# A change to a kernel

A Trainium2 kernel in raw Bass. Each change is traced through the code before it is run; then its result is given, and at the end why.

## The inputs

From the reference program:

~~~python
kernel_name = 'mk_adaln_ffn_d1_seqx_r4_6805c0'
~~~

The reference program's inputs, by name, type and shape:

~~~text
x: float32 [128, 64, 1024]
itok_B_78_3631: int32 [128]
L0_cond_log_dt: float32 [64]
L0_cond_C: float32 [64, 64, 2]
L0_cond_log_A_real: float32 [64, 64]
L0_cond_A_imag: float32 [64, 64]
L0_cond_D: float32 [64]
L0_ffn_router_weight: float32 [64, 1024]
L0_ffn_router_bias: float32 [64]
L0_ffn_expert_bias: float32 [64, 1024]
~~~

## The kernel

This version passes the check below. Parts that the changes do not touch are left out, as marked.

~~~python
from contextlib import ExitStack
import numpy as np
import concourse.bass as bass
from concourse import mybir
F32 = mybir.dt.float32
F32R = mybir.dt.float32r
I32 = mybir.dt.int32
ALU = mybir.AluOpType
ACT = mybir.ActivationFunctionType
P = 128
B, H, L = 128, 64, 1024
N, E, TOP = 64, 64, 8
NC = L // P
HALF = NC // 2
G = H // 2
UNROLL = 4
HB = 2 * UNROLL
NI, NA = 64, L // 64
NJ = NI + 2 * NA
ROW = P + L
ROUND = 1.5 * 2.0 ** 23
ROUND18 = 1.5 * 2.0 ** 5
TWO_PI = 6.283184
LOWEST = -3.4028235e38
LN2_HI, LN2_LO = 0.693359375, -2.12194440e-4
LOG2_E = 1.4426950408889634
EXP_SERIES = (1.0 / 5040, 1.0 / 720, 1.0 / 120, 1.0 / 24, 1.0 / 6, 0.5, 1.0)
def inverse_two_pi_parts():
    x = 1.0 / (2.0 * np.pi)
    c1 = np.round(x * 2 ** 14) / 2 ** 14
    c2 = np.round((x - c1) * 2 ** 26) / 2 ** 26
    return float(c1), float(c2), float(x - c1 - c2)
def build(nc, x, x_rev, lens, modes, d_skip, router, router_bias, expert_bias, steps, offsets, l_index,
          identity, out):
    ctx = ExitStack()
    with ctx:
        def sb(name, shape, dt=F32):
            return ctx.enter_context(nc.sbuf_tensor(name, shape, dt))
        def ps(name, shape):
            return ctx.enter_context(nc.psum_tensor(name, shape, F32))
        def sem(name):
            return ctx.enter_context(nc.semaphore(name))
        filters = nc.dram_tensor("filters", [H, ROW], F32, kind="Internal").ap()
# ... lines 44 to 46 left out
        u_hi = [sb(f"u_hi{i}", [P, NC, 2, B], F32R) for i in range(2)]
        u_lo = [sb(f"u_lo{i}", [P, NC, 2, B], F32R) for i in range(2)]
        toe = [sb(f"toe{i}", [P, L]) for i in range(4)]
        toe_hi = [sb(f"toe_hi{i}", [P, L], F32R) for i in range(2)]
        toe_lo = [sb(f"toe_lo{i}", [P, L], F32R) for i in range(2)]
        zs = [sb(f"zs{i}", [P, NC, 2, B]) for i in range(4)]
        mask = sb("mask", [P, NC, B])
        len_i = sb("len_i", [P, B], I32)
        len_f = sb("len_f", [P, B])
        l_idx = sb("l_idx", [P, NC])
        rwt = sb("rwt", [P, NC, E])
        rbias = sb("rbias", [P, 1])
        ebt = sb("ebt", [P, L])
        ebt_hi = sb("ebt_hi", [P, L], F32R)
        ebt_lo = sb("ebt_lo", [P, L], F32R)
        ident = sb("ident", [P, P])
        ones = sb("ones", [P, P], F32R)
        logit_t = sb("logit_t", [P, 2 * B])
# ... lines 65 to 73 left out
        weight2 = sb("weight2", [P, 2, 2, E])
        weight_t = sb("weight_t", [P, 2 * B], F32R)
        md = sb("md", [P, 5, H])
        dsk = sb("dsk", [1, H])
        st = sb("st", [P, NJ])
        off = sb("off", [P, NJ])
        cx = sb("cx", [P, 26, H])
        qx = sb("qx", [P, 6, H])
        cb_hi = sb("cb_hi", [P, H], F32R)
        ci = sb("ci", [P, 2, H], I32)
        turn_hi = sb("turn_hi", [P, H])
        turn_lo = sb("turn_lo", [P, H])
        decay = sb("decay", [P, H])
        coef_own = sb("coef_own", [P, H])
        coef_oth = sb("coef_oth", [P, H])
        ph = sb("ph", [P, HB, NJ])
        ph_int = sb("ph_int", [P, HB, NJ])
        ph_lo = sb("ph_lo", [P, HB, NJ])
        dec = sb("dec", [P, HB, NI + NA])
# ... lines 93 to 99 left out
        zeros = sb("zeros", [H, P])
# ... lines 101 to 104 left out
        logit_p = bank_t[:, 0:256]
# ... lines 106 to 122 left out
        const_step = sem("const_step")
# ... lines 124 to 131 left out
        tab_pool = sem("tab_pool")
# ... lines 133 to 137 left out
        toe_hi_ready = sem("toe_hi_ready")
        toe_lo_ready = sem("toe_lo_ready")
        u_hi_ready = sem("u_hi_ready")
        u_lo_ready = sem("u_lo_ready")
        conv_half = sem("conv_half")
        z_half = sem("z_half")
        logits_mm = sem("logits_mm")
        logit_t_ready = sem("logit_t_ready")
        token_mm = sem("token_mm")
        halves_ready = sem("halves_ready")
        token_ready = sem("token_ready")
        max_step = sem("max_step")
        exp_done = sem("exp_done")
# ... lines 151 to 165 left out
        def run(eng, group, last):
            for g in range(UNROLL):
                group(g, 0, g)
            with eng.Fori(1, G // UNROLL - 1, 1) as it:
                for k in range(UNROLL):
                    group(it * UNROLL + k, it, k)
            for g in range(G - UNROLL, last):
                group(g, g // UNROLL, g % UNROLL)
        def bias_in(g, half):
            if isinstance(g, int) and g == G - 1 and half == 1:
                return y[0][:, :, :].rearrange("p (t q j) b -> p t q (j b)", t=2, q=2)
            return bias_p[:, :, :, :]
        def there(g):
            return 0 <= g < G if isinstance(g, int) else True
        @block.sync
        def _(sp):
            sp.dma_start(md[:, :, :], modes).then_inc(modes_loaded, 16)
            sp.dma_start(us[0][:, :, :, :], x_rev[0]).then_inc(u_loaded[0], 16)
            sp.dma_start(st[:, :], steps).then_inc(steps_loaded, 16)
            sp.dma_start(off[:, :], offsets).then_inc(steps_loaded, 16)
            sp.dma_start(dsk[:, :], d_skip).then_inc(steps_loaded, 16)
            sp.dma_start(len_i[:, :], lens).then_inc(consts_loaded, 16)
            sp.dma_start(l_idx[:, :], l_index).then_inc(consts_loaded, 16)
            sp.dma_start(rwt[:, :, :], router).then_inc(consts_loaded, 16)
            sp.dma_start(rbias[:, :], router_bias).then_inc(consts_loaded, 16)
            sp.dma_start(ebt[:, :], expert_bias).then_inc(consts_loaded, 16)
            sp.dma_start(ident[:, :], identity).then_inc(consts_loaded, 16)
            sp.dma_start(us[1][:, :, :, :], x_rev[1]).then_inc(u_loaded[1], 16)
            sp.wait_ge(zeros_made, 1)
            sp.dma_start(filters[:, 0:P], zeros[:, :]).then_inc(pad_written, 16)
            def write_filter(g):
                sp.wait_ge(k_full, g + 1)
                sp.dma_start(filters[bass.ts(g, 2), P:ROW].rearrange("s (a i) -> a s i", a=NA), k_sb[:, :, :])\
                  .then_inc(filter_written, 16)
            def load_toeplitz(g, k):
                for j in range(2):
                    slot = (2 * k + j) % 4
                    if not (isinstance(g, int) and g < 2):
                        sp.wait_ge(toe_lo_ready, 2 * g + j - 3)
                    if j == 0:
                        sp.wait_ge(filter_written, 16 * g + 16)
                    sp.dma_start(toe[slot][:, :], toeplitz[2 * g + j]).then_inc(toe_loaded[slot], 16)
            sp.wait_ge(pad_written, 16)
            write_filter(0)
            sp.wait_ge(filter_written, 16)
            for half in range(2):
                cols = slice(half * L // 2, (half + 1) * L // 2)
                sp.dma_start(toe[0][:, cols], toeplitz[0][:, cols])\
                  .then_inc(toe_loaded[0] if half else first_loaded, 16)
            sp.dma_start(toe[1][:, :], toeplitz[1]).then_inc(toe_loaded[1], 16)
            write_filter(1)
            def group(g, it, k):
                if there(g + 2):
                    sp.wait_ge(u_lo_ready, g + 1)
                    sp.dma_start(us[k % 2][:, :, :, :], x_rev[g + 2]).then_inc(u_loaded[k % 2], 16)
                if there(g + 1):
                    load_toeplitz(g + 1, k + 1)
                if there(g - 2):
                    for half in range(2):
                        if half == 1 and not there(g - 1):
                            sp.wait_ge(last_final, 1)
                        else:
                            sp.wait_ge(final, 2 * g - 3 + half)
                        cs = slice(half * HALF, (half + 1) * HALF)
                        sp.dma_start(out[g - 2].rearrange("p (c n) -> p c n", c=NC)[:, cs, :],
                                     zs[(k - 2) % 4][:, cs, :, :].rearrange("p c j b -> p c (j b)"))\
                          .then_inc(out_stored[(k - 2) % 4], 16)
                if there(g):
                    sp.dma_start(xs[k % 2][:, :, :, :], x[g]).then_inc(x_loaded[k % 2], 16)
                if there(g + 2):
                    write_filter(g + 2)
            run(sp, group, G + 2)
            for i in range(4):
                sp.wait_ge(out_stored[i], 32 * (G // 4))
        @block.gpsimd
        def _(pool):
            nc.gpsimd.memset(zeros[:, :], 0.0).then_inc(zeros_made, 1)
            nc.gpsimd.memset(ones[:, :].bitcast(F32), 1.0).then_inc(zeros_made, 1)
            def tables(nb, c0=0, c1=HB, done=tab_pool):
                n = c1 - c0
                hs = slice(c0, c1) if isinstance(nb, int) and nb == 0 else bass.ts(nb, HB)
                if not (isinstance(nb, int) and nb == 0):
                    pool.wait_ge(tab_dve, 10 * nb)
                def along_steps(a, width=NJ):
                    return a[:, hs].unsqueeze(2).broadcast_to([P, n, width])
                def for_channels(a, width=NJ):
                    return a[:, 0:width].unsqueeze(1).broadcast_to([P, n, width])
                nc.gpsimd.tensor_tensor(ph[:, c0:c1, :], along_steps(turn_hi), for_channels(st), ALU.mult)\
                  .then_inc(done, 1)
                nc.gpsimd.tensor_tensor(ph_lo[:, c0:c1, :], along_steps(turn_lo), for_channels(st), ALU.mult)\
                  .then_inc(done, 1)
                pool.wait_ge(done, 4 * nb + 1)
                nc.gpsimd.tensor_tensor(ph[:, c0:c1, :], ph[:, c0:c1, :], for_channels(off), ALU.add)\
                  .then_inc(done, 1)
                nc.gpsimd.tensor_tensor(dec[:, c0:c1, :], along_steps(decay, NI + NA), for_channels(st, NI + NA),
                                        ALU.mult).then_inc(done, 1)
            def residual(g, it, k, half):
                cs = slice(half * HALF, (half + 1) * HALF)
                pool.wait_ge(x_loaded[k % 2], 32 * it + 16 * (k // 2) + 16)
                pool.wait_ge(mixed, 2 * g + half + 1)
                nc.gpsimd.tensor_tensor(zs[k % 4][:, cs, :, :], zs[k % 4][:, cs, :, :], xs[k % 2][:, cs, :, :],
                                        ALU.add).then_inc(final, 1)
            def split_toeplitz(g, k, j):
                pool.wait_ge(toe_hi_ready, 2 * g + j + 1)
                nc.gpsimd.tensor_tensor(toe_lo[j][:, :], toe[(2 * k + j) % 4][:, :], toe_hi[j][:, :].bitcast(F32),
                                        ALU.subtract).then_inc(toe_lo_ready, 1)
            def step(n, o, a, b, op):
                if n:
                    pool.wait_ge(quotient_step, n)
                nc.gpsimd.tensor_tensor(o, a, b, op).then_inc(quotient_step, 1)
            pool.wait_ge(modes_loaded, 16)
            pool.wait_ge(exps_ready, 1)
            are, aim, c_re, c_im = cx[:, 13, :], md[:, 2, :], md[:, 3, :], md[:, 4, :]
            q = [qx[:, i, :] for i in range(6)]
# ... lines 280 to 287 left out
            step(8, q[4], q[4], q[5], ALU.add)
            pool.wait_ge(turns_ready, 1)
            pool.wait_ge(steps_loaded, 48)
            tables(0, 0, 2, head_pool)
            tables(0, 2, HB)
            pool.wait_ge(u_hi_ready, 1)
            nc.gpsimd.tensor_tensor(u_lo[0][:, :, :, :], us[0][:, :, :, :], u_hi[0][:, :, :, :].bitcast(F32),
                                    ALU.subtract).then_inc(u_lo_ready, 1)
            pool.wait_ge(toe_lo_ready, 1)
            def group(g, it, k):
                if there(g):
                    split_toeplitz(g, k, 1)
                if there(g - 2):
                    residual(g - 2, it, k - 2, 0)
                if there(g + 1):
                    split_toeplitz(g + 1, k + 1, 0)
                if there(g - 2) and there(g - 1):
                    residual(g - 2, it, k - 2, 1)
                if k == 0 and there(g + UNROLL):
                    tables(it + 1)
            run(pool, group, G + 2)
        @block.scalar
        def _(act):
            def split(g, it, k):
                act.wait_ge(u_loaded[k % 2], 32 * it + 16 * (k // 2) + 16)
                if not (isinstance(g, int) and g < 2):
                    act.wait_ge(conv_half, 4 * g - 4)
                nc.scalar.activation(u_hi[k % 2][:, :, :, :], us[k % 2][:, :, :, :], ACT.Copy)\
                  .then_inc(u_hi_ready, 1)
            def tables(nb, c0=0, c1=HB):
                act.wait_ge(tab_dve, 10 * nb + 5)
                nc.scalar.activation(sn[:, c0:c1, :], ph[:, c0:c1, :], ACT.Sin, scale=TWO_PI).then_inc(tab_act, 1)
                act.wait_ge(tab_pool, 4 * nb + 4)
                nc.scalar.activation(ex[:, c0:c1, :], dec[:, c0:c1, :], ACT.Exp).then_inc(tab_act, 1)
            def take_filter(g):
                if not (isinstance(g, int) and g == 0):
                    act.wait_ge(filter_written, 16 * g)
                act.wait_ge(filter_mm, g + 1)
                nc.scalar.activation(k_sb[:, :, :].rearrange("a j i -> a (j i)"), filter_p, ACT.Copy)\
                  .then_inc(k_copied, 1)
            def split_toeplitz(g, it, k, j):
                slot = (2 * k + j) % 4
                act.wait_ge(toe_loaded[slot], 32 * it + 16 * ((2 * k + j) // 4) + 16)
                if not (isinstance(g, int) and g == 0):
                    act.wait_ge(conv_half, 4 * g + 2 * j - 2)
                nc.scalar.activation(toe_hi[j][:, :], toe[slot][:, :], ACT.Copy).then_inc(toe_hi_ready, 1)
            act.wait_ge(const_hi, 1)
            nc.scalar.activation(cb_hi[:, :], cx[:, 0, :], ACT.Copy).then_inc(const_hi, 1)
            split(0, 0, 0)
            act.wait_ge(const_hi, 3)
            nc.scalar.activation(cx[:, 10, :], cx[:, 9, :], ACT.Sin, scale=TWO_PI).then_inc(const_hi, 1)
            nc.scalar.activation(cx[:, 11, :], cx[:, 9, :], ACT.Sin, scale=TWO_PI / 2).then_inc(const_hi, 1)
            act.wait_ge(head_pool, 4)
            nc.scalar.activation(ex[:, 0:2, :], dec[:, 0:2, :], ACT.Exp).then_inc(head_act, 1)
            act.wait_ge(head_dve, 5)
            nc.scalar.activation(sn[:, 0:2, :], ph[:, 0:2, :], ACT.Sin, scale=TWO_PI).then_inc(head_act, 1)
            take_filter(0)
            tables(0, 2)
            act.wait_ge(consts_loaded, 96)
            nc.scalar.activation(ebt_hi[:, :], ebt[:, :], ACT.Copy).then_inc(expert_hi_ready, 1)
            take_filter(1)
            for half in range(2):
                cols = slice(half * L // 2, (half + 1) * L // 2)
                act.wait_ge(toe_loaded[0] if half else first_loaded, 16)
                nc.scalar.activation(toe_hi[0][:, cols], toe[0][:, cols], ACT.Copy).then_inc(first_hi_ready, 1)
            act.wait_ge(first_hi_ready, 2)
            act.sem_inc(toe_hi_ready, 1)
            def group(g, it, k):
                if there(g - 2):
                    act.wait_ge(weight_mm, g - 1)
                    if not (isinstance(g, int) and g == 2):
                        act.wait_ge(bias_mm, 2 * (g - 2))
                    nc.scalar.activation(weight_t[:, :], weight_p, ACT.Copy).then_inc(weight_hi_ready, 1)
                if there(g):
                    split_toeplitz(g, it, k, 1)
                if there(g - 1):
                    act.wait_ge(logits_mm, g)
                    nc.scalar.activation(logit_t[:, :], logit_p, ACT.Identity, bias=rbias[:, 0:1])\
                      .then_inc(logit_t_ready, 1)
                if there(g + 1):
                    split(g + 1, it, k + 1)
                if k == 2 and there(g + UNROLL - k):
                    tables(it + 1)
                if there(g - 1):
                    act.wait_ge(token_mm, g)
                    if not (isinstance(g, int) and g == 1):
                        act.wait_ge(token_ready, g - 1)
                    nc.scalar.activation(halves[:, :, :, :].rearrange("p j t e -> p (j t e)"), token_p, ACT.Copy)\
                      .then_inc(halves_ready, 1)
                if there(g + 1):
                    split_toeplitz(g + 1, it, k + 1, 0)
                if there(g - 1):
                    act.wait_ge(max_step, 3 * g)
                    for j in range(2):
                        ins = nc.scalar.activation(escore[:, j, :], token[:, j, :], ACT.Exp,
                                                   bias=neg_max[:, j:j + 1], accum_out=esum[:, j:j + 1])
                    ins.then_inc(exp_done, 1)
                if there(g + 2):
                    take_filter(g + 2)
            run(act, group, G + 2)
        @block.vector
        def _(dve):
            steps_done = [0]
            def link(ins, behind=0):
                steps_done[0] += 1
                ins.then_inc(const_step, 1)
                dve.wait_ge(const_step, steps_done[0] - behind)
            def tt(o, a, b, op, behind=0):
                link(nc.vector.tensor_tensor(o, a, b, op), behind)
            def ts(o, a, s1, s2, op0, op1, behind=0):
                link(nc.vector.tensor_scalar(o, a, s1, s2, op0, op1), behind)
            def stt(o, a, s, b, op0, op1, behind=0):
                link(nc.vector.scalar_tensor_tensor(o, a, s, b, op0, op1), behind)
            steady = (tab_pool, tab_dve, tab_act)
            head = (head_pool, head_dve, head_act)
            def reduce_phases(nb, c0, c1, from_pool, done, from_act, steps):
                t, whole, low = (a[:, c0:c1, :] for a in (ph, ph_int, ph_lo))
                for n in steps:
                    if n == 0:
                        dve.wait_ge(from_pool, 4 * nb + 3)
                    else:
                        dve.wait_ge(done, 10 * nb + n)
                    if n in (0, 3):
                        ins = nc.vector.tensor_scalar(whole, t, ROUND, ROUND, ALU.add, ALU.subtract)
                    elif n in (1, 4):
                        ins = nc.vector.tensor_tensor(t, t, whole, ALU.subtract)
                    else:
                        ins = nc.vector.tensor_tensor(t, t, low, ALU.add)
                    ins.then_inc(done, 1)
            def make_tables(nb, c0, c1, from_pool, done, from_act):
                n = c1 - c0
                hs = slice(c0, c1) if isinstance(nb, int) and nb == 0 else bass.ts(nb, HB)
                dve.wait_ge(from_act, 2 * nb + 2)
                if not (isinstance(nb, int) and nb == 0):
                    dve.wait_ge(filter_mm, UNROLL * nb)
                nc.vector.tensor_tensor(tab_v[:, c0:c1, :], sn[:, c0:c1, 0:NI], ex[:, c0:c1, 0:NI], ALU.mult)\
                  .then_inc(done, 1)
                nc.vector.tensor_tensor(w_own[:, c0:c1, :], sn[:, c0:c1, NI:NI + NA],
                                        coef_own[:, hs].unsqueeze(2).broadcast_to([P, n, NA]), ALU.mult)\
                  .then_inc(done, 1)
                nc.vector.tensor_tensor(w_oth[:, c0:c1, :], sn[:, c0:c1, NI + NA:NJ],
                                        coef_oth[:, hs].unsqueeze(2).broadcast_to([P, n, NA]), ALU.mult)\
                  .then_inc(done, 1)
                dve.wait_ge(done, 10 * nb + 8)
                nc.vector.tensor_tensor(w_own[:, c0:c1, :], w_own[:, c0:c1, :], w_oth[:, c0:c1, :], ALU.add)\
                  .then_inc(done, 1)
                dve.wait_ge(done, 10 * nb + 9)
                nc.vector.tensor_tensor(tab_w[:, c0:c1, :], w_own[:, c0:c1, :], ex[:, c0:c1, NI:NI + NA], ALU.mult)\
                  .then_inc(done, 1)
            c = [cx[:, i, :] for i in range(26)]
            dve.wait_ge(modes_loaded, 16)
            pair_x, pair_k, pair_r, pair_q = md[:, 0:2, :], cx[:, 14:16, :], cx[:, 16:18, :], cx[:, 18:20, :]
            ts(pair_k, pair_x, LOG2_E, ROUND, ALU.mult, ALU.add)
            ts(pair_k, pair_k, ROUND, None, ALU.subtract, ALU.bypass)
            ts(pair_k, pair_k, -126.0, 127.0, ALU.max, ALU.min)
            stt(pair_r, pair_k, -LN2_HI, pair_x, ALU.mult, ALU.add)
            stt(pair_r, pair_k, -LN2_LO, pair_r, ALU.mult, ALU.add)
            ts(pair_q, pair_r, EXP_SERIES[0], None, ALU.mult, ALU.bypass)
            for term in EXP_SERIES[1:-1]:
                stt(pair_q, pair_q, term, pair_r, ALU.add, ALU.mult)
            ts(ci[:, :, :], pair_k, 127.0, 2.0 ** 23, ALU.add, ALU.mult, behind=1)
            stt(pair_q, pair_q, EXP_SERIES[-1], pair_r, ALU.add, ALU.mult)
            stt(cx[:, 12:14, :], pair_q, 1.0, ci[:, :, :].bitcast(F32), ALU.add, ALU.mult)
            dt, are, aim = cx[:, 12, :], cx[:, 13, :], md[:, 2, :]
            dve.sem_inc(exps_ready, 1)
            tt(c[0], aim, dt, ALU.mult)
            dve.sem_inc(const_hi, 1)
            stt(decay[:, :], are, -1.0, dt, ALU.mult, ALU.mult)
            c1, c2, c3 = inverse_two_pi_parts()
# ... lines 457 to 489 left out
            tt(c[8], turn_hi[:, :], turn_lo[:, :], ALU.add, behind=1)
            stt(c[18], two_k, -1.0, c[18], ALU.add, ALU.add, behind=1)
            ts(c[7], c[8], ROUND, ROUND, ALU.add, ALU.subtract)
            tt(c[9], c[8], c[7], ALU.subtract)
            dve.sem_inc(const_hi, 1)
            dve.wait_ge(quotient_step, 9)
            link(nc.vector.reciprocal(c[24], qx[:, 0, :]))
            tt(c[25], qx[:, 2, :], c[24], ALU.mult, behind=1)
            tt(c[6], qx[:, 4, :], c[24], ALU.mult, behind=1)
            reduce_phases(0, 0, 2, *head, steps=(0,))
            dve.wait_ge(const_hi, 5)
            stt(c[19], c[11], -2.0, c[11], ALU.mult, ALU.mult, behind=1)
            tt(c[21], c[17], c[10], ALU.mult, behind=1)
            reduce_phases(0, 0, 2, *head, steps=(1,))
            tt(c[20], c[19], c[17], ALU.mult, behind=1)
            reduce_phases(0, 0, 2, *head, steps=(2,))
            tt(c[5], c[6], c[21], ALU.mult, behind=1)
            reduce_phases(0, 0, 2, *head, steps=(3,))
            tt(c[20], c[20], c[18], ALU.add, behind=1)
            reduce_phases(0, 0, 2, *head, steps=(4,))
            tt(c[7], c[25], c[21], ALU.mult, behind=1)
            tt(c[3], c[25], c[20], ALU.mult, behind=1)
            tt(c[8], c[6], c[20], ALU.mult, behind=1)
            tt(c[22], c[3], c[5], ALU.add, behind=1)
            tt(c[23], c[8], c[7], ALU.subtract, behind=1)
            ts(coef_own[0:N, :], cx[0:N, 22, :], 2.0, None, ALU.mult, ALU.bypass, behind=1)
            ts(coef_own[N:P, :], cx[N:P, 22, :], -2.0, None, ALU.mult, ALU.bypass, behind=1)
            ts(coef_oth[:, :], c[23], 2.0, None, ALU.mult, ALU.bypass)
            def add_skip(g):
                dve.wait_ge(k_copied, g + 1)
                nc.vector.tensor_tensor(k_sb[0:1, :, 0], k_sb[0:1, :, 0], dsk[0:1, bass.ts(g, 2)], ALU.add)\
                  .then_inc(k_full, 1)
            def split(g, k):
                dve.wait_ge(u_hi_ready, g + 1)
                nc.vector.tensor_tensor(u_lo[k % 2][:, :, :, :], us[k % 2][:, :, :, :],
                                        u_hi[k % 2][:, :, :, :].bitcast(F32), ALU.subtract)\
                  .then_inc(u_lo_ready, 1)
            def masked(g, it, k, j, half):
                cs = slice(half * HALF, (half + 1) * HALF)
                if j == 0 and half == 0 and not (isinstance(g, int) and g < 4):
                    dve.wait_ge(out_stored[k], 32 * it)
                dve.wait_ge(conv_half, 4 * g + 2 * j + half + 1)
                nc.vector.tensor_tensor(zs[k][:, cs, j, :], y[j][:, cs, :], mask[:, cs, :], ALU.mult)\
                  .then_inc(z_half, 1)
            def add_logits(g):
                dve.wait_ge(halves_ready, g + 1)
                if not (isinstance(g, int) and g == 0):
                    dve.wait_ge(exp_done, g)
                nc.vector.tensor_tensor(token[:, :, :], halves[:, :, 0, :], halves[:, :, 1, :], ALU.add)\
                  .then_inc(token_ready, 1)
            def softmax(g):
                for j in range(2):
                    nc.vector.max(top8[:, j, :], token[:, j, :]).then_inc(max_step, 1)
                dve.wait_ge(max_step, 3 * g + 2)
                nc.vector.tensor_scalar(neg_max[:, :], top8[:, :, 0], -1.0, None, ALU.mult, ALU.bypass)\
                  .then_inc(max_step, 1)
                for j in range(2):
                    ins = nc.vector.match_replace(out=dropped[:, j, :], in_to_replace=top8[:, j, :],
                                                  in_values=token[:, j, :], imm_value=LOWEST)
                ins.then_inc(drop_done, 1)
                dve.wait_ge(exp_done, g + 1)
                nc.vector.reciprocal(rsum[:, :], esum[:, :]).then_inc(kept_step, 1)
                dve.wait_ge(drop_done, g + 1)
                nc.vector.scalar_tensor_tensor(kept[:, :, :], dropped[:, :, :], LOWEST, escore[:, :, :],
                                               ALU.is_equal, ALU.mult).then_inc(kept_step, 1)
                dve.wait_ge(kept_step, 2 * g + 2)
                if not (isinstance(g, int) and g == 0):
                    dve.wait_ge(weight_mm, g)
                nc.vector.tensor_tensor(weight2[:, :, :, :], kept[:, :, :].unsqueeze(2).broadcast_to([P, 2, 2, E]),
                                        rsum[:, :].unsqueeze(2).unsqueeze(3).broadcast_to([P, 2, 2, E]), ALU.mult)\
                  .then_inc(weights_ready, 1)
            def low_weights(g):
                dve.wait_ge(weight_hi_ready, g + 1)
                nc.vector.tensor_tensor(weight_t[E:P, :], weight_p[E:P, :], weight_t[E:P, :].bitcast(F32),
                                        ALU.subtract).then_inc(weight_t_ready, 1)
            def scale(g, k, half):
                dve.wait_ge(wsum_mm, g + 1)
                zv = zs[k % 4][:, half * HALF:(half + 1) * HALF, :, :].rearrange("p c j b -> p c (j b)")
                nc.vector.tensor_tensor(zv, zv, wsum_p.unsqueeze(1).broadcast_to([P, HALF, 2 * B]), ALU.mult)\
                  .then_inc(scaled, 1)
            def mix(g, k, half):
                cs = slice(half * HALF, (half + 1) * HALF)
                dve.wait_ge(scaled, 2 * g + half + 1)
                dve.wait_ge(bias_mm, 2 * g + half + 1)
                zv = zs[k % 4][:, cs, :, :].rearrange("p (q t) j b -> p q t (j b)", t=2)
                nc.vector.tensor_tensor(zv, zv, bias_in(g, half).rearrange("p t q n -> p q t n"), ALU.add)\
                  .then_inc(mixed, 1)
            def last_residual():
                cs = slice(HALF, NC)
                dve.wait_ge(x_loaded[(G - 1) % 2], 16 * (G // 2))
                dve.wait_ge(mixed, 2 * G)
                nc.vector.tensor_tensor(zs[(G - 1) % 4][:, cs, :, :], zs[(G - 1) % 4][:, cs, :, :],
                                        xs[(G - 1) % 2][:, cs, :, :], ALU.add).then_inc(last_final, 1)
            make_tables(0, 0, 2, *head)
            reduce_phases(0, 2, HB, *steady, steps=(0, 1))
# ... lines 585 to 589 left out
            for cc in range(NC):
                nc.vector.tensor_scalar(mask[:, cc, :], len_f[:, :], l_idx[:, cc:cc + 1], None, ALU.is_gt,
                                        ALU.bypass).then_inc(mask_ready, 1)
            make_tables(0, 2, HB, *steady)
            for half in range(2):
                cols = slice(half * L // 2, (half + 1) * L // 2)
                dve.wait_ge(first_hi_ready, half + 1)
                nc.vector.tensor_tensor(toe_lo[0][:, cols], toe[0][:, cols], toe_hi[0][:, cols].bitcast(F32),
                                        ALU.subtract).then_inc(first_lo_ready, 1)
            dve.wait_ge(first_lo_ready, 2)
            dve.sem_inc(toe_lo_ready, 1)
            dve.wait_ge(mask_ready, 1 + NC)
            dve.wait_ge(expert_hi_ready, 1)
            nc.vector.tensor_tensor(ebt_lo[:, :], ebt[:, :], ebt_hi[:, :].bitcast(F32), ALU.subtract)\
              .then_inc(expert_lo_ready, 1)
            add_skip(1)
            def group(g, it, k):
                tables_next = there(g + UNROLL - k)
                if there(g - 2):
                    low_weights(g - 2)
                if there(g):
                    masked(g, it, k, 0, 0)
                if there(g - 2):
                    scale(g - 2, k - 2, 0)
                    scale(g - 2, k - 2, 1)
                    mix(g - 2, k - 2, 0)
                if tables_next and k == 1:
                    reduce_phases(it + 1, 0, HB, *steady, steps=(0, 1))
                if there(g + 1):
                    split(g + 1, k + 1)
                if there(g):
                    masked(g, it, k, 0, 1)
                if tables_next and k == 2:
                    make_tables(it + 1, 0, HB, *steady)
                if there(g - 1):
                    add_logits(g - 1)
                    dve.wait_ge(token_ready, g)
                if there(g - 2) and there(g):
                    mix(g - 2, k - 2, 1)
                if there(g - 1):
                    softmax(g - 1)
                if there(g - 2) and not there(g):
                    mix(g - 2, k - 2, 1)
                if tables_next and k == 1:
                    reduce_phases(it + 1, 0, HB, *steady, steps=(2, 3, 4))
                if there(g):
                    masked(g, it, k, 1, 0)
                if there(g + 2):
                    add_skip(g + 2)
                if there(g):
                    masked(g, it, k, 1, 1)
            run(dve, group, G + 2)
            last_residual()
        @block.tensor
        def _(pe):
            def filters_of(g, it, k):
                if isinstance(g, int) and g == 0:
                    pe.wait_ge(head_dve, 10)
                else:
                    pe.wait_ge(tab_dve, 10 * (it + k // UNROLL) + 10)
                    pe.wait_ge(k_copied, g)
                if not (isinstance(g, int) and g < 4):
                    pe.wait_ge(scaled, 2 * g - 6)
                for j in range(2):
                    hb = 2 * (k % UNROLL) + j
                    ins = nc.tensor.matmul(filter_p[:, j * NI:(j + 1) * NI], tab_w[:, hb, :], tab_v[:, hb, :],
                                           start=True, stop=True)
                ins.then_inc(filter_mm, 1)
            def convolve(g, it, k, j, half):
                first = HALF * half
                if isinstance(g, int) and g == 0 and j == 0:
                    pe.wait_ge(first_lo_ready, half + 1)
                elif half == 0:
                    pe.wait_ge(toe_lo_ready, 2 * g + j + 1)
                if half == 0:
                    if j == 0:
                        pe.wait_ge(u_lo_ready, g + 1)
                if not (isinstance(g, int) and g == 0):
                    pe.wait_ge(z_half, 4 * g + 2 * j + half - 3)
                parts = ((toe_hi[j], u_hi[k % 2]), (toe_hi[j], u_lo[k % 2]), (toe_lo[j], u_hi[k % 2]))
                work = [(0, 0)] + [(d, p) for d in range(1, first + HALF) for p in range(3)] + [(0, 1), (0, 2)]
                for n, (d, p) in enumerate(work):
                    tile, u = parts[p]
                    lo, hi = max(first, d), first + HALF
                    ins = nc.tensor.matmul(y[j][:, lo:hi, :], tile[:, d * P:(d + 1) * P],
                                           u[:, lo - d:hi - d, j, :], start=(n == 0), stop=(n == len(work) - 1))
                ins.then_inc(conv_half, 1)
            def logits(g, k):
                pe.wait_ge(z_half, 4 * g + 4)
                if not (isinstance(g, int) and g == 0):
                    pe.wait_ge(halves_ready, g)
                    pe.wait_ge(weight_t_ready, g)
                for q in range(NC // 2):
                    for odd in range(2):
                        ins = nc.tensor.matmul(logit_p[odd * E:(odd + 1) * E, :], rwt[:, 2 * q + odd, :],
                                               zs[k % 4][:, 2 * q + odd, :, :], start=(q == 0),
                                               stop=(q == NC // 2 - 1))
                ins.then_inc(logits_mm, 1)
            def tokens(g):
                pe.wait_ge(logit_t_ready, g + 1)
                for j in range(2):
                    ins = nc.tensor.transpose(token_p[:, j * P:(j + 1) * P], logit_t[:, j * B:(j + 1) * B],
                                              ident[:, :])
                ins.then_inc(token_mm, 1)
            def weights(g):
                pe.wait_ge(weights_ready, g + 1)
                if not (isinstance(g, int) and g == 0):
                    pe.wait_ge(weight_t_ready, g)
                for j in range(2):
                    ins = nc.tensor.transpose(weight_p[:, j * B:(j + 1) * B],
                                              weight2[:, j, :, :].rearrange("p t e -> p (t e)"), ident[:, :])
                ins.then_inc(weight_mm, 1)
            def weight_sums(g):
                if not (isinstance(g, int) and g == 0):
                    pe.wait_ge(scaled, 2 * g)
                pe.wait_ge(k_copied, min(g + 4, G) if isinstance(g, int) else g + 4)
                pe.wait_ge(weight_t_ready, g + 1)
                nc.tensor.matmul(wsum_p, ones[:, :], weight_t[:, :], start=True, stop=True)\
                  .then_inc(wsum_mm, 1)
            def bias(g, half):
                if isinstance(g, int) and g == 0 and half == 0:
                    pe.wait_ge(expert_lo_ready, 1)
                if isinstance(g, int) and g == G - 1 and half == 1:
                    pe.wait_ge(z_half, 4 * G)
                elif not (isinstance(g, int) and g == 0 and half == 0):
                    pe.wait_ge(mixed, 2 * g + half)
                for q in range(2):
                    for odd in range(2):
                        cols = bass.ts(4 * half + 2 * q + odd, P)
                        nc.tensor.matmul(bias_in(g, half)[:, odd, q, :], ebt_hi[:, cols], weight_t[:, :],
                                         start=True, stop=False)
                        ins = nc.tensor.matmul(bias_in(g, half)[:, odd, q, :], ebt_lo[:, cols], weight_t[:, :],
                                               start=False, stop=True)
                ins.then_inc(bias_mm, 1)
            filters_of(0, 0, 0)
            filters_of(1, 0, 1)
            pe.wait_ge(consts_loaded, 96)
            pe.wait_ge(zeros_made, 2)
            def group(g, it, k):
                if there(g):
                    convolve(g, it, k, 0, 0)
                if there(g - 2):
                    weight_sums(g - 2)
                if there(g - 1):
                    logits(g - 1, k - 1)
                if there(g - 2):
                    bias(g - 2, 0)
                if there(g):
                    convolve(g, it, k, 0, 1)
                if there(g - 1):
                    tokens(g - 1)
                if there(g - 2):
                    bias(g - 2, 1)
                if there(g):
                    convolve(g, it, k, 1, 0)
                if there(g + 2):
                    filters_of(g + 2, it, k + 2)
                if there(g):
                    convolve(g, it, k, 1, 1)
                if there(g - 1):
                    weights(g - 1)
            run(pe, group, G + 2)
def kernel(x, itok_B_78_3631, L0_cond_log_dt, L0_cond_C, L0_cond_log_A_real, L0_cond_A_imag, L0_cond_D,
# ... lines 753 to 760 left out
    def twice(a):
        return np.concatenate([a.T, a.T], axis=0)
    modes = np.stack([np.broadcast_to(log_dt, (P, H)), twice(log_a), twice(a_im), twice(c_in[:, :, 0]),
                      twice(c_in[:, :, 1])], axis=1)
    steps = np.concatenate([np.arange(NI), NI * np.arange(NA), NI * np.arange(NA)])
# ... lines 766 to 785 left out
    aps = {name: nc.dram_tensor(f"in_{name}", a.shape, mybir.dt.from_np(a.dtype), kind="ExternalInput").ap()
           for name, a in sent.items()}
    out = nc.dram_tensor("out_dram", (G, P, 2 * L), F32, kind="ExternalOutput").ap()
# ... lines 789 to 793 left out
~~~

## The check

Each version is built for the chip and then run in the instruction-level simulator with its race detector on. The run must end, and the outputs must be finite and agree with the reference within bounds. A version can fail by a data race, a semaphore race, a deadlock, NaN or inf, wrong values, a read of memory that it has not written, or a refusal by the build. The simulator fills memory that was never written with NaN and refuses most reads of bytes that still belong to an earlier tile.

## Change 1, to the kernel above

~~~diff
--- before.py
+++ after.py
@@ -77,7 +77,7 @@
         dsk = sb("dsk", [1, H])
         st = sb("st", [P, NJ])
         off = sb("off", [P, NJ])
-        cx = sb("cx", [P, 26, H])
+        cx = sb("cx", [P, 24, H])
         qx = sb("qx", [P, 6, H])
         cb_hi = sb("cb_hi", [P, H], F32R)
         ci = sb("ci", [P, 2, H], I32)
@@ -345,13 +345,13 @@
             tables(0, 2)
             act.wait_ge(consts_loaded, 96)
             nc.scalar.activation(ebt_hi[:, :], ebt[:, :], ACT.Copy).then_inc(expert_hi_ready, 1)
-            take_filter(1)
             for half in range(2):
                 cols = slice(half * L // 2, (half + 1) * L // 2)
                 act.wait_ge(toe_loaded[0] if half else first_loaded, 16)
                 nc.scalar.activation(toe_hi[0][:, cols], toe[0][:, cols], ACT.Copy).then_inc(first_hi_ready, 1)
             act.wait_ge(first_hi_ready, 2)
             act.sem_inc(toe_hi_ready, 1)
+            take_filter(1)
             def group(g, it, k):
                 if there(g - 2):
                     act.wait_ge(weight_mm, g - 1)
@@ -434,20 +434,29 @@
                 dve.wait_ge(done, 10 * nb + 9)
                 nc.vector.tensor_tensor(tab_w[:, c0:c1, :], w_own[:, c0:c1, :], ex[:, c0:c1, NI:NI + NA], ALU.mult)\
                   .then_inc(done, 1)
-            c = [cx[:, i, :] for i in range(26)]
+            c = [cx[:, i, :] for i in range(24)]
             dve.wait_ge(modes_loaded, 16)
-            pair_x, pair_k, pair_r, pair_q = md[:, 0:2, :], cx[:, 14:16, :], cx[:, 16:18, :], cx[:, 18:20, :]
-            ts(pair_k, pair_x, LOG2_E, ROUND, ALU.mult, ALU.add)
-            ts(pair_k, pair_k, ROUND, None, ALU.subtract, ALU.bypass)
-            ts(pair_k, pair_k, -126.0, 127.0, ALU.max, ALU.min)
-            stt(pair_r, pair_k, -LN2_HI, pair_x, ALU.mult, ALU.add)
-            stt(pair_r, pair_k, -LN2_LO, pair_r, ALU.mult, ALU.add)
-            ts(pair_q, pair_r, EXP_SERIES[0], None, ALU.mult, ALU.bypass)
-            for term in EXP_SERIES[1:-1]:
-                stt(pair_q, pair_q, term, pair_r, ALU.add, ALU.mult)
-            ts(ci[:, :, :], pair_k, 127.0, 2.0 ** 23, ALU.add, ALU.mult, behind=1)
-            stt(pair_q, pair_q, EXP_SERIES[-1], pair_r, ALU.add, ALU.mult)
-            stt(cx[:, 12:14, :], pair_q, 1.0, ci[:, :, :].bitcast(F32), ALU.add, ALU.mult)
+            both = ((md[:, 0, :], c[14], c[16], c[18], 0), (md[:, 1, :], c[15], c[17], c[19], 1))
+            for x_in, k, _, _, _ in both:
+                ts(k, x_in, LOG2_E, ROUND, ALU.mult, ALU.add, behind=1)
+            for _, k, _, _, _ in both:
+                ts(k, k, ROUND, None, ALU.subtract, ALU.bypass, behind=1)
+            for _, k, _, _, _ in both:
+                ts(k, k, -126.0, 127.0, ALU.max, ALU.min, behind=1)
+            for x_in, k, rest, _, _ in both:
+                stt(rest, k, -LN2_HI, x_in, ALU.mult, ALU.add, behind=1)
+            for _, k, rest, _, _ in both:
+                stt(rest, k, -LN2_LO, rest, ALU.mult, ALU.add, behind=1)
+            for _, _, rest, q, _ in both:
+                ts(q, rest, EXP_SERIES[0], None, ALU.mult, ALU.bypass, behind=1)
+            for term in EXP_SERIES[1:]:
+                for _, _, rest, q, _ in both:
+                    stt(q, q, term, rest, ALU.add, ALU.mult, behind=1)
+            for _, k, _, _, j in both:
+                ts(ci[:, j, :], k, 127.0, 2.0 ** 23, ALU.add, ALU.mult, behind=1)
+            for _, _, _, q, j in both:
+                stt(cx[:, 12 + j, :], q, 1.0, ci[:, j, :].bitcast(F32), ALU.add, ALU.mult, behind=1)
+            dve.wait_ge(const_step, steps_done[0])
             dt, are, aim = cx[:, 12, :], cx[:, 13, :], md[:, 2, :]
             dve.sem_inc(exps_ready, 1)
             tt(c[0], aim, dt, ALU.mult)
@@ -493,9 +502,9 @@
             tt(c[9], c[8], c[7], ALU.subtract)
             dve.sem_inc(const_hi, 1)
             dve.wait_ge(quotient_step, 9)
-            link(nc.vector.reciprocal(c[24], qx[:, 0, :]))
-            tt(c[25], qx[:, 2, :], c[24], ALU.mult, behind=1)
-            tt(c[6], qx[:, 4, :], c[24], ALU.mult, behind=1)
+            link(nc.vector.reciprocal(c[22], qx[:, 0, :]))
+            stt(c[23], qx[:, 2, :], 2.0, c[22], ALU.mult, ALU.mult, behind=1)
+            stt(c[6], qx[:, 4, :], 2.0, c[22], ALU.mult, ALU.mult, behind=1)
             reduce_phases(0, 0, 2, *head, steps=(0,))
             dve.wait_ge(const_hi, 5)
             stt(c[19], c[11], -2.0, c[11], ALU.mult, ALU.mult, behind=1)
@@ -507,14 +516,12 @@
             reduce_phases(0, 0, 2, *head, steps=(3,))
             tt(c[20], c[20], c[18], ALU.add, behind=1)
             reduce_phases(0, 0, 2, *head, steps=(4,))
-            tt(c[7], c[25], c[21], ALU.mult, behind=1)
-            tt(c[3], c[25], c[20], ALU.mult, behind=1)
+            tt(c[7], c[23], c[21], ALU.mult, behind=1)
+            tt(c[3], c[23], c[20], ALU.mult, behind=1)
             tt(c[8], c[6], c[20], ALU.mult, behind=1)
-            tt(c[22], c[3], c[5], ALU.add, behind=1)
-            tt(c[23], c[8], c[7], ALU.subtract, behind=1)
-            ts(coef_own[0:N, :], cx[0:N, 22, :], 2.0, None, ALU.mult, ALU.bypass, behind=1)
-            ts(coef_own[N:P, :], cx[N:P, 22, :], -2.0, None, ALU.mult, ALU.bypass, behind=1)
-            ts(coef_oth[:, :], c[23], 2.0, None, ALU.mult, ALU.bypass)
+            tt(coef_own[0:N, :], cx[0:N, 3, :], cx[0:N, 5, :], ALU.add, behind=1)
+            stt(coef_own[N:P, :], cx[N:P, 3, :], -1.0, cx[N:P, 5, :], ALU.mult, ALU.subtract, behind=1)
+            tt(coef_oth[:, :], c[8], c[7], ALU.subtract)
             def add_skip(g):
                 dve.wait_ge(k_copied, g + 1)
                 nc.vector.tensor_tensor(k_sb[0:1, :, 0], k_sb[0:1, :, 0], dsk[0:1, bass.ts(g, 2)], ALU.add)\
~~~

### Trace

**Step 1. Diff by hunk.**
- `cx` goes from 26 to 24 rows of H.
- ACT: `take_filter(1)` moves from before the two `toe_hi[0]` copies to after `act.sem_inc(toe_hi_ready, 1)`. It touches `filter_p`, `k_sb`, `filter_written`, `filter_mm`, `k_copied`.
- DVE: the exponential of `md[:, 0:2, :]` becomes two interleaved chains, c[14]/c[16]/c[18]/ci 0 and c[15]/c[17]/c[19]/ci 1, with `behind=1` and a closing wait.
- DVE: the reciprocal goes to c[22]. c[23] and c[6] now carry a factor of 2.
- DVE: c[7] and c[3] read c[23]; `coef_own` and `coef_oth` are formed without the last doubling.

**Step 2. Does any index leave the smaller `cx`?** The highest printed rows are now c[22] and c[23]. Hidden DVE lines are unchanged, so a printed verdict needs only their later consumers. After the reciprocal, the printed reads are c[11], c[17], c[10], c[19], c[20], c[18], c[21], c[6], c[23], c[3], c[5], c[7], c[8]. None expects an older value in row 22 or 23. ACT's printed reads are rows 0, 9 and 11, and Pool names row 13. Part of the constants code (457 to 489) and of Pool's quotient (280 to 287) is left out and is not guessed at. Space shrinks.

**Step 3. Are the interleaved chains ordered?** `link` increments `const_step` and then waits for `steps_done - behind`. With `behind=1`, operation n+1 issues after n-1 completes. Operations 1 and 2 write c[14] and c[15]; after 2 the wait is 1, so operation 3 reads finished c[14]. After 3 the wait is 2, so 4 reads finished c[15]. Each round has two operations, so every dependence has distance two. The first wait is for value 0 and is met at once. The Trainium skill says a same-engine read after write needs a semaphore; these waits supply it.

**Step 4. Middle and end of the chain.** Six rounds before the series make 12 operations. `EXP_SERIES[1:]` has six terms, giving operations 13 to 24. Operations 25 and 26 write ci 0 and ci 1 from c[14] and c[15], finished since operations 5 and 6. Operation 27 reads q0 (23) and ci 0 (25); the wait after 26 is 25. Operation 28 reads ci 1 (26); the wait after 27 is 26. Then `dve.wait_ge(const_step, steps_done[0])` waits for 28. Hence `dve.sem_inc(exps_ready, 1)`, a sequencer action, follows completed cx rows 12 and 13, and Pool may read row 13.

**Step 5. Same arithmetic?** The old code ran the middle terms in a loop and the last separately; `(q + term) * rest` is the same for all six. `md` row 0 gives row 12, `dt`; row 1 gives row 13, `are`. The old pair slices 14:16, 16:18, 18:20 map onto the same rows. The ci conversion keeps its int32 output and bitcast. Values agree.

**Step 6. Reciprocal group.** Before it, `tt(c[9], ...)` has `behind=0`, so older DVE accesses to rows 22 and 23 are done. Call the reciprocal r; its link waits r. c[23] is r+1 and c[6] is r+2; both read c[22], complete. c[19] is r+3, c[21] r+4, c[20] r+5 (reads r+3; the wait after r+4 is r+3). c[5] is r+6 and reads c[21] at r+4; the wait after r+5 is r+4. The c[20] update is r+7 and reads r+5; wait r+5. c[7] is r+8 and reads c[23] and c[21], old enough. c[3] is r+9 and reads c[20] from r+7; the wait after r+8 is r+7. c[8] is r+10.

**Step 7. Do the new coefficient operations read finished rows?** `coef_own[0:N]` is r+11 and reads c[3] (r+9); the wait after r+10 is r+9, enough. `coef_own[N:P]` is r+12 with the same inputs. `coef_oth` is r+13 and reads c[8] (r+10) and c[7] (r+8); the wait after r+12 is r+11. It has `behind=0`, so `make_tables(0, 0, 2, *head)` sees everything complete.

**Step 8. Signs and factors.** c[23] = 2·q2/q0 and c[6] = 2·q4/q0, so c[3], c[5], c[7], c[8] are each doubled. The lower half is c[3] + c[5], formerly 2·(sum). The upper half is c[3]·(-1) - c[5], which equals minus the doubled sum. `coef_oth` is c[8] - c[7], doubled already. c[6] has no other printed reader. The upper-half inputs both start at partition 64, so the different-quadrant hazard of "VectorE: DVE Perf Modes" does not arise.

**Step 9. Can the moved `take_filter(1)` close a cycle?** ACT now waits `first_loaded` 16 and `toe_loaded[0]` 16 first. SP issues those after `filter_written` 16, from `write_filter(0)`, which needs `k_full` 1, hence `k_copied` 1 from `take_filter(0)`. That is earlier on ACT. `add_skip(0)` is in lines left out. `write_filter(1)`, needing `k_full` 2, stands after all these loads. DVE's waits for `first_hi_ready` 1 and 2 precede `add_skip(1)` and need no second filter. Then `take_filter(1)` finds `filter_written` 16 and needs `filter_mm` 2; PE's `filters_of(1)` needs `tab_dve` 10 and `k_copied` 1, and its tables come from `tables(0, 2)`, earlier on ACT. No cycle.

**Step 10. Can PE overrun `filter_p` while its read is later?** PE may now run `convolve(0, ..., 0, 0)`, `(0, 1)` and `(1, 0)` first, all into `y`. The next filter write, `filters_of(2)`, waits `k_copied` 2. The first logits, tokens and weights come after it in PE order; `weight_sums(0)` also waits `k_copied` 4. The bank layout is left out, but in the loop `take_filter(g + 2)` has no ordering against `convolve(g, ..., 1, 1)`, a relation unchanged here, and no convolve ever waits on `k_copied`; the printed lines give no sign of a shared bank.

**Step 11. Later counts.** `k_sb` is overwritten by `take_filter(1)` only after `filter_written` 16, i.e. after filter 0 left. `take_filter(2)` at group 0 waits 32. In a middle trip, g = 10, `take_filter(12)` waits 192 and `filter_mm` 13, untouched; the last, filter 31, waits 496. `toe_hi_ready` reaches 1 before group 0 makes it 2, as Pool's `split_toeplitz(0, 0, 1)` requires.

**Step 12. Weighing.** No fault was found. The riskiest new access is operation 27's read of ci 0 and q0, closed by the `behind=1` wait for 25 after operation 26; the publication to Pool is closed by the explicit final `const_step` wait. Residual doubt lies in the hidden lines and PSUM layout. The forecast is a pass.

Verdict before the run: it passes the check (chance of passing: 91 in 100).

### Result

The version passed the check.

## Why change 1 passed

A near version was refused by the build:

~~~text
AssertionError: ran out of SBUF while allocating tensor zeros (dt.float32[64, 128]); need 512B, have 384B (base=228960, top=229344)
  line 845, in kernel: build(nc, out=out, **aps)
  line 103, in build: zeros = sb("zeros", [H, P])
  line 38, in sb: return ctx.enter_context(nc.sbuf_tensor(name, shape, dt))
~~~

From that version to this one (the hunks that bear on the fault; 14 others are left out):

~~~diff
--- before.py
+++ after.py
@@ -51,6 +51,4 @@
         toe_lo = [sb(f"toe_lo{i}", [P, L], F32R) for i in range(2)]
         zs = [sb(f"zs{i}", [P, NC, 2, B]) for i in range(4)]
-        z_hi = sb("z_hi", [P, NC, 2, B], F32R)
-        z_lo = sb("z_lo", [P, NC, 2, B], F32R)
         mask = sb("mask", [P, NC, B])
         len_i = sb("len_i", [P, B], I32)
@@ -58,5 +56,4 @@
         l_idx = sb("l_idx", [P, NC])
         rwt = sb("rwt", [P, NC, E])
-        rwt_parts = sb("rwt_parts", [P, NC, 2, E], F32R)
         rbias = sb("rbias", [P, 1])
         ebt = sb("ebt", [P, L])
@@ -81,5 +78,5 @@
         st = sb("st", [P, NJ])
         off = sb("off", [P, NJ])
-        cx = sb("cx", [P, 26, H])
+        cx = sb("cx", [P, 24, H])
         qx = sb("qx", [P, 6, H])
         cb_hi = sb("cb_hi", [P, H], F32R)
@@ -468,5 +435,5 @@
                 nc.vector.tensor_tensor(tab_w[:, c0:c1, :], w_own[:, c0:c1, :], ex[:, c0:c1, NI:NI + NA], ALU.mult)\
                   .then_inc(done, 1)
-            c = [cx[:, i, :] for i in range(26)]
+            c = [cx[:, i, :] for i in range(24)]
             dve.wait_ge(modes_loaded, 16)
             both = ((md[:, 0, :], c[14], c[16], c[18], 0), (md[:, 1, :], c[15], c[17], c[19], 1))
@@ -536,7 +503,7 @@
             dve.sem_inc(const_hi, 1)
             dve.wait_ge(quotient_step, 9)
-            link(nc.vector.reciprocal(c[24], qx[:, 0, :]))
-            stt(c[25], qx[:, 2, :], 2.0, c[24], ALU.mult, ALU.mult, behind=1)
-            stt(c[6], qx[:, 4, :], 2.0, c[24], ALU.mult, ALU.mult, behind=1)
+            link(nc.vector.reciprocal(c[22], qx[:, 0, :]))
+            stt(c[23], qx[:, 2, :], 2.0, c[22], ALU.mult, ALU.mult, behind=1)
+            stt(c[6], qx[:, 4, :], 2.0, c[22], ALU.mult, ALU.mult, behind=1)
             reduce_phases(0, 0, 2, *head, steps=(0,))
             dve.wait_ge(const_hi, 5)
@@ -550,6 +517,6 @@
             tt(c[20], c[20], c[18], ALU.add, behind=1)
             reduce_phases(0, 0, 2, *head, steps=(4,))
-            tt(c[7], c[25], c[21], ALU.mult, behind=1)
-            tt(c[3], c[25], c[20], ALU.mult, behind=1)
+            tt(c[7], c[23], c[21], ALU.mult, behind=1)
+            tt(c[3], c[23], c[20], ALU.mult, behind=1)
             tt(c[8], c[6], c[20], ALU.mult, behind=1)
             tt(coef_own[0:N, :], cx[0:N, 3, :], cx[0:N, 5, :], ALU.add, behind=1)
~~~

On the DVE, the smaller `cx` and the two rewritten chains could break; the moved `take_filter(1)` is a separate risk on ACT, which step 9 clears of a cycle. `cx = sb("cx", [P, 24, H])` is safe because the old c[24] and c[25] became c[22] and c[23]. The old sums in those rows are gone: `coef_own` and `coef_oth` are formed directly from c[3], c[5], c[8] and c[7].

Order is kept by `behind=1`. After c[8] the wait covers c[3], and after the second `coef_own` half it covers c[8]. In the exponential, two alternating chains keep every dependence at least two operations apart, and `dve.wait_ge(const_step, steps_done[0])` precedes `exps_ready`.

The near version held 26 rows of `cx` plus `z_hi`, `z_lo` and `rwt_parts`. Its message says that `zeros` needs 512 B and has 384 B, so it was 128 B short. Two rows of `cx` are 2 · 64 · 4 = 512 B. `z_hi` and `z_lo` are 8192 B each and `rwt_parts` is 4096 B, so the listed hunks free 20992 B per partition.

The kernel before this change also has 26 rows and fits, because the three large buffers are absent. The shrink is therefore not what makes this version fit. By the message's numbers, those 512 B alone would have covered the near version's shortfall at `zeros` (not run).

On a chip. No chip run of this version is shown, and a pass in the simulator leaves that open.

The trace in hindsight. The forecast was right. Steps 6 to 8 decide it, with step 2 for the rows and steps 3 and 4 for the exponential.

Step 2: "ACT's printed reads are rows 0, 9 and 11" is false. ACT reads rows 0 and 9 and writes rows 10 and 11. Its list of reads after the reciprocal also leaves out c[22], which the operations that write c[23] and c[6] read.

Step 3: "every dependence has distance two" is false. Operation 27 reads q0 from operation 23, a distance of four; two is the minimum.

Step 10: "PE may now run `convolve(0, ..., 0, 0)`, `(0, 1)` and `(1, 0)` first" is false for `(1, 0)`. It waits for `toe_lo_ready` 2, which needs ACT's group 0 copy, after `take_filter(1)`. Its bank conclusion rested on left-out lines; the pass settles that in the simulator only.

To carry over. When a scratch tensor loses rows and its values are renumbered, check that the reused rows have no remaining reader and that each delayed wait still covers the newest input. When an ACT copy out of PSUM moves later, list the PE writes that its old place held back.
